# A change to a kernel

A Trainium2 kernel in raw Bass. Each change is traced through the code before it is run; then its result is given, and at the end why.

## The inputs

From the reference program:

~~~python
kernel_name = 'mk_xattn_ffn_d1_seqx_r2_d0a17a'
~~~

The reference program's inputs, by name, type and shape:

~~~text
x: float32 [4, 1024, 1024]
ctx_2048: float32 [4, 1024, 1024]
mask_Bx1xS2_ff0: float32 [4, 1, 1024]
L0_ffn_router_w: float32 [32, 1024]
L0_ffn_e_bias: float32 [32]
L0_ffn_W_gate: float32 [32, 1024, 512]
L0_ffn_W_up: float32 [32, 1024, 512]
L0_ffn_W_down: float32 [32, 512, 1024]
L0_ffn_shared_gate: float32 [1024, 1024]
L0_ffn_shared_up: float32 [1024, 1024]
L0_ffn_shared_down: float32 [1024, 1024]
~~~

## The kernel

This version passes the check below. Parts that the changes do not touch are left out, as marked.

~~~python
from contextlib import ExitStack
import numpy as np
import concourse.bass as bass
from concourse import mybir
ALU = mybir.AluOpType
ACT = mybir.ActivationFunctionType
AX = mybir.AxisListType
F32 = mybir.dt.float32
F16 = mybir.dt.float16
BF16 = mybir.dt.bfloat16
I32 = mybir.dt.int32
U32 = mybir.dt.uint32
P = 128
# ... lines 14 to 18 left out
X_SCALE = 2.0 ** 10
W_SCALE = 2.0 ** 4
H_SCALE = 2.0 ** -2
UP_PROJ = 1.0 / (X_SCALE * W_SCALE)
DOWN_PROJ = 1.0 / (H_SCALE * W_SCALE)
NO_SLOT = 1.0e6
ROUTED_SCALE = 2.5
def moe_kernel(nc, x, ctx_in, mask, router_t, e_bias, w_gate, w_up, w_down, sh_gate, sh_up, sh_down, out,
# ... lines 27 to 38 stand in the diff
    KD = D // P
    KS = SI // P
    KI = I // P
    BATCH_TILES = 8
    HALF = 512
    CH = 4
    XCHUNKS = T // (CH * P)
    CCHUNKS = XCHUNKS - 2
    COLS = 2 * E
    with ExitStack() as stack:
        def sb(name, shape, dt):
            return stack.enter_context(nc.sbuf_tensor(name, shape, dt))
        def sem(name):
            return stack.enter_context(nc.semaphore(name))
        W = sb("W", [P, 49152], F16)
        BIG = sb("BIG", [P, 24576], BF16)
        X = sb("X", [P, 2 * NT * D], F32)
        FR = sb("FR", [P, 4096], F32)
        XT = sb("XT", [P, 2 * KD * G], F16)
        HH = sb("HH", [P, 2 * KS * G], F16)
        SG = sb("SG", [P, 5 * G], F32)
        identf = sb("identf", [P, P], F32)
# ... lines 61 to 90 left out
        g_idx = sb("g_idx", [P, NT, 8], U32)
# ... lines 92 to 94 left out
        e_idx = sb("e_idx", [P, NT, 8], U32)
# ... lines 96 to 99 left out
        r_den = sb("r_den", [P, NT], F32)
        r_pos = sb("r_pos", [P, NT, TOPK], F32)
        r_ge = sb("r_ge", [P, NT, TOPK], F32)
        picks = sb("picks", [P, NT, E], BF16)
        cum = sb("cum", [P, E], F32)
# ... lines 105 to 116 stand in the diff
        SW = [[wview((2 * m + v) * 8192, 8, 1024) for v in range(2)] for m in range(3)]
        EW = [[[wview(b * 24576 + (2 * m + v) * 4096, KI if m == 2 else KD, D if m == 2 else I) for v in range(2)]
               for m in range(3)] for b in range(2)]
        p1_slot = [W[:, s * 8192:(s + 1) * 8192].bitcast(F32) for s in range(4)]
        sw_stage = [W[:, 32768 + 4096 * s:32768 + 4096 * (s + 1)].bitcast(F32) for s in range(4)]
# ... lines 122 to 125 left out
        mask_first = X[:, 3 * D:4 * D]
        M_main = BIG[:, 22528:24576].bitcast(F32)
        M_first = XT[:, :].bitcast(F32)
        ew_stage = [BIG[:, 4096 * m:4096 * (m + 1)].bitcast(F32) for m in range(6)]
        xbuf = [X[:, b * NT * D:(b + 1) * NT * D].rearrange("p (t d) -> p t d", t=NT) for b in range(2)]
        xn = [FR[:, j * D:(j + 1) * D] for j in range(NT)]
        xqT = FR[:, 2048:3072].bitcast(BF16).rearrange("p (k t) -> p k t", k=KD)
        xq = [FR[:, 3072 + 512 * j:3072 + 512 * (j + 1)].bitcast(BF16) for j in range(NT)]
        xT = [XT[:, v * KD * G:(v + 1) * KD * G].rearrange("p (k t) -> p k t", k=KD) for v in range(2)]
        hT = [HH[:, v * KS * G:(v + 1) * KS * G].rearrange("p (k t) -> p k t", k=KS) for v in range(2)]
        eT = [XT[:, v * KD * G:v * KD * G + KD * C].rearrange("p (k t) -> p k t", k=KD) for v in range(2)]
        ehT = [HH[:, v * KS * G:v * KS * G + KI * C].rearrange("p (k t) -> p k t", k=KI) for v in range(2)]
        sig = [SG[:, b * G:(b + 1) * G] for b in range(2)]
        h32 = [SG[:, (2 + b) * G:(3 + b) * G] for b in range(2)]
        gup = SG[:, 4 * G:5 * G]
# ... lines 141 to 155 stand in the diff
        ld_small = sem("ld_small")
        ld_first = [sem(f"ld_first{t}") for t in range(2 * CH)]
        ld_p1 = [sem(f"ld_p1_{s}") for s in range(4)]
        ld_c0 = [sem(f"ld_c0_{m}") for m in range(4)]
        ld_sw = [sem(f"ld_sw{s}") for s in range(7)]
        ld_x = [sem(f"ld_x{b}") for b in range(2)]
        ld_mask = sem("ld_mask")
        ld_ctx = [sem(f"ld_ctx{b}") for b in range(2)]
        ld_tab = sem("ld_tab")
        ld_ew = [sem(f"ld_ew{m}") for m in range(6)]
        ld_xg = [sem(f"ld_xg{b}") for b in range(2)]
        st_init = sem("st_init")
        st_xn = [sem(f"st_xn{j}") for j in range(NT)]
        st_out = [sem(f"st_out{b}") for b in range(2)]
        st_slot = sem("st_slot")
        st_y = [sem(f"st_y{b}") for b in range(2)]
        consts_ready = sem("consts_ready")
        pool_step = sem("pool_step")
        ve1_ready, rs1_ready, nb1_ready, ln1_done, p1_done = map(sem, ("ve1_ready", "rs1_ready", "nb1_ready", "ln1_done", "p1_done"))
        amax_ready, amax_all, scales_ready = map(sem, ("amax_ready", "amax_all", "scales_ready"))
        sw_hi, sw_lo, rw_hi, rw_lo = map(sem, ("sw_hi", "sw_lo", "rw_hi", "rw_lo"))
        pe_gu, pe_xq, pe_xa, pe_xt, pe_dn, pe_lg, pe_lt, pe_pos = map(
            sem, ("pe_gu", "pe_xq", "pe_xa", "pe_xt", "pe_dn", "pe_lg", "pe_lt", "pe_pos"))
        a_v, a_cv, a_xq, a_xn, a_xh, a_sig, a_hh, a_lg, a_sc = map(
            sem, ("a_v", "a_cv", "a_xq", "a_xn", "a_xh", "a_sig", "a_hh", "a_lg", "a_sc"))
        d_q, d_cq, d_x2, d_var, d_nb, d_xl, d_t, d_h, d_hl, d_out, d_picks, d_route, d_chain = map(
# ... lines 182 to 189 stand in the diff
                return
            eng.wait_ge(s, value)
        def settle(eng):
            eng.wait_ge(consts_ready, 2)
        def carry(engine, col):
            return engine.tensor_tensor(expo[:, col:col + 1], expo[:, 0:1], expo[:, 0:1], ALU.add)
        class Chain:
            def __init__(self, eng, s):
                self.eng, self.s, self.before, self.n = eng, s, 0, 0
            def do(self, ins):
                ins.then_inc(self.s, 1)
                self.n += 1
            def sync(self):
                self.eng.wait_ge(self.s, self.before + self.n)
            def link(self, ins):
                self.do(ins)
                self.sync()
            def close(self):
                self.before, self.n = self.before + self.n, 0
        SW_PIECES = [(m, k, 4, ih) for ih in range(2) for m in range(2) for k in (0, 4)]
        SW_PIECES += [(2, k, 2, nh) for nh in range(2) for k in (0, 2, 4, 6)]
        FIRST_SPLITS = [(4, 5), (6, 7), (), (), (), (8, 9), (10,), (11, 12), (13, 14, 15)]
        sw_dram = [sh_gate, sh_up, sh_down]
        def p1_loads(c):
            return c // 4 + (c % 4 > 1)
        def sw_slot(n):
# ... lines 216 to 221 stand in the diff
        @block.sync
        def _(sp):
            def p1_load(c):
                wait(sp, p1_done, c - 3)
                src, r = (x, c * CH * P) if c < XCHUNKS else (ctx_in, (c - XCHUNKS + 2) * CH * P)
                if c < 2:
                    for t in range(CH):
                        at = (c * CH + t) * P
                        sp.dma_start(p1_slot[c][:, t * D:(t + 1) * D], x[at:at + P, :]).then_inc(ld_first[c * CH + t], 16)
                    return
                sp.dma_start(p1_slot[c % 4].rearrange("p (t d) -> p t d", t=CH),
                             src[r:r + CH * P, :].rearrange("(t p) d -> p t d", p=P)).then_inc(ld_p1[c % 4], 16)
            def sw_load(n):
                s, stage = sw_slot(n)
                if n < 8:
                    wait(sp, sw_lo, n - 3)
                elif n < 11:
                    wait(sp, d_cq, n - 6)
                else:
                    wait(sp, sw_lo, n - 2)
# ... lines 242 to 245 left out
            def x_load(f, b):
                sp.dma_start(xbuf[b], rows(x, f * G, G).rearrange("(t p) d -> p t d", p=P)).then_inc(ld_x[b], 16)
            def ctx_load(t, slot):
                sp.dma_start(ctx_ring[slot], rows(ctx_in, t * P, P)).then_inc(ld_ctx[slot], 16)
            def mask_load(f):
                sp.dma_start(mask_first if isinstance(f, int) and f == 0 else mask_sb, rows(mask, f >> 2, 1).squeeze(0).partition_broadcast(P)).then_inc(ld_mask, 16)
            for c in range(XCHUNKS):
                p1_load(c)
                if c == 3:
                    sp.wait_ge(consts_ready, 2)
                    sp.dma_start(out[T:T + C, :].rearrange("(t p) d -> p t d", p=HC),
                                 zeros.rearrange("p (t d) -> p t d", t=2)).then_inc(st_init, 16)
                    sp.dma_start(slot_dram.rearrange("(e s) w -> e s w", e=E), slot_init).then_inc(st_init, 16)
# ... lines 259 to 271 left out
            def xn_stores(f):
                for j in range(NT):
                    wait(sp, a_xn, 2 * f + j + 1)
                    sp.dma_start(rows(xn_dram, f * G + j * P, P), xn[j]).then_inc(st_xn[j], 16)
            def group(g, r, front=True, ctx=2):
                first = isinstance(g, int) and g == 0
                if front:
                    if first:
                        wait(sp, p_xm, 2)
                    wait(sp, st_out[1 - r], (g + r) * 16)
                    x_load(g + 1, 1 - r)
                    wait(sp, p_xm, 2 * g + 2)
                    if first:
                        wait(sp, d_cq, 8)
# ... lines 286 to 289 left out
                if ctx == 2:
                    if not first:
                        wait(sp, d_cq, 2 * g + 9)
                        ctx_load(2 * g + 10, 0)
                    wait(sp, d_cq, 2 * g + (9 if first else 10))
# ... lines 295 to 297 left out
                if first:
                    wait(sp, d_cq, 10)
                    ctx_load(10, 0)
                for j in range(NT):
                    wait(sp, d_out, 4 * g + 2 * j + 2)
                    sp.dma_start(rows(out, g * G + j * P, P), xbuf[r][:, j, :]).then_inc(st_out[r], 16)
            xn_stores(0)
            group(0, 0)
            group(1, 1)
            with sp.Fori(1, 5) as pair:
                group(pair * 2, 0)
                group(pair * 2 + 1, 1)
# ... lines 310 to 329 stand in the diff
                    wait(sp, x_lo, e * 6 + (m - 5))
                    ew_load(e, m)
            sp.wait_ge(st_y[0], 16 * E)
            sp.wait_ge(st_y[1], 16 * E)
        @block.gpsimd
        def _(pool):
            gp = nc.gpsimd
            ch = Chain(pool, pool_step)
            ch.do(gp.memset(zeros, 0.0))
            ch.do(gp.iota(slot_init[:, :, 0], [[1, C]], base=T, channel_multiplier=0,
                          allow_small_or_imprecise_dtypes=True))
            ch.do(gp.memset(slot_init[:, :, 1], 0.0))
            ch.do(gp.memset(identf[:, :], 0.0))
            ch.do(gp.memset(tri[:, :], 1.0))
            ch.do(gp.memset(ones[:, :], 1.0))
            ch.do(gp.memset(sel[:, :], 0.0))
            ch.do(gp.memset(expo[:, :], -0.5))
            ch.do(gp.memset(cum[:, :], 0.0))
            ch.do(gp.memset(cumb[:, :], 0.0))
            ch.do(gp.iota(iota_e[:, :], [[1, E]], base=0, channel_multiplier=0, allow_small_or_imprecise_dtypes=True))
            ch.do(gp.iota(tokid[:, :], [[P, NT]], base=0, channel_multiplier=1, allow_small_or_imprecise_dtypes=True))
            ch.sync()
            ch.do(gp.affine_select(out=identf[:, :], in_=identf[:, :], compare_op=ALU.not_equal, fill=1.0, base=0,
                                   pattern=[[-1, P]], channel_multiplier=1))
            ch.do(gp.affine_select(out=tri[:, :], in_=tri[:, :], compare_op=ALU.is_gt, fill=0.0, base=0,
                                   pattern=[[1, P]], channel_multiplier=-1))
            for half in range(2):
# ... lines 357 to 362 stand in the diff
            for n in range(2):
                pool.wait_ge(amax_ready, n + 1)
                gp.partition_all_reduce(sc1[:, 4 * n + 1:4 * n + 2], sc1[:, 4 * n:4 * n + 1], P,
                                        bass.bass_isa.ReduceOp.max).then_inc(amax_all, 1)
            def pool_carry(before):
                wait(pool, p_carry, before)
                carry(gp, 2).then_inc(p_carry, 1)
            def add_mask(f, b):
                pool.wait_ge(ld_mask, 16 * f + 16)
                for j in range(NT):
                    pool.wait_ge(a_v, 2 * f + j + 1)
                    gp.tensor_tensor(xbuf[b][:, j, :], xbuf[b][:, j, :],
                                     mask_first if isinstance(f, int) and f == 0 else mask_sb, ALU.add).then_inc(p_xm, 1)
            def rstd2(f):
                wait(pool, a_xn, 2 * f)
                for j in range(NT):
                    pool.wait_ge(d_var, 2 * f + j + 1)
                    gp.tensor_tensor(rs2[:, j:j + 1], ve2[:, j:j + 1], expo[:, 0:1], ALU.pow).then_inc(p_rs, 1)
            def fill_slots(g):
                pool.wait_ge(d_route, g + 1)
                pool_carry(g)
                for m in range(NT * TOPK):
                    gp.indirect_dma_start(out=slot_dram[:, :],
                                          out_offset=bass.IndirectOffsetOnAxis(ap=dest[:, m:m + 1], axis=0),
                                          in_=payload[:, m, :], in_offset=None,
                                          bounds_check=E * C - 1, oob_is_err=False).then_inc(st_slot, 16)
# ... lines 389 to 395 left out
                fill_slots(g)
            group(0, 0)
            group(1, 1)
            with pool.Fori(1, 5) as pair:
                group(pair * 2, 0)
# ... lines 401 to 410 stand in the diff
            def cols(e):
                return bass.ds(e * 2, 2)
            def gather(e, b, step, carries):
# ... lines 414 to 434 stand in the diff
            pool.wait_ge(pe_xt, 4 * GROUPS)
            gather(0, 0, SLOT_STEPS + 1, GROUPS)
            gather(1, 1, SLOT_STEPS + 2, GROUPS + 1)
            for b in range(2):
                pool.wait_ge(st_out[b], 16 * GROUPS)
            def expert(e, b, more=True):
                if more:
                    steps, carries = e * 2 + (SLOT_STEPS + 2), e * 4 + (GROUPS + 2)
                    pool.wait_ge(x_xt, e * 3 + 3)
                    pool_carry(carries)
                    gather(e + 2, b, steps + 1, carries + 1)
                    steps, carries = steps + 1, carries + 2
                else:
                    steps = SLOT_STEPS + 2 + 2 * (E - 2) + (e - (E - 2))
                    carries = 4 * (E - 2) + GROUPS + 2 + 2 * (e - (E - 2))
                if b == 1:
                    pool.wait_ge(st_y[0], e * 16 + 16)
                else:
                    wait(pool, st_y[1], e * 16)
                pool_carry(carries)
                scatter(e, b, steps + 1, carries + 1)
# ... lines 456 to 465 left out
        def _(act):
            ac = nc.scalar
            def split_hi(n):
# ... lines 469 to 475 left out
                ac.activation(SW[m][0][:, k0:k0 + k, ih * 512:(ih + 1) * 512],
                              stage.rearrange("p (k i) -> p k i", k=k), ACT.Copy, scale=W_SCALE).then_inc(sw_hi, 1)
# ... lines 478 to 480 left out
            ac.activation(rw[:, :, 0:E], rw_f, ACT.Copy, scale=W_SCALE).then_inc(rw_hi, 1)
            for c in range(XCHUNKS):
                act.wait_ge(nb1_ready, c + 1)
                for t in range(CH):
                    at = p1_slot[c % 4][:, t * D:(t + 1) * D]
                    n = c * CH + t
                    ins = ac.activation(at, at, ACT.Identity, bias=b1[:, n:n + 1], scale=a1[:, n:n + 1])
                ins.then_inc(ln1_done, 1)
            def x_scaled(f, b):
                settle(act)
                act.wait_ge(ld_x[b], 16 * (f // 2 + 1) if isinstance(f, int) else (f - b) * 8 + 16)
                for j in range(NT):
# ... lines 493 to 496 left out
                    ac.activation(xn[j], xbuf[b][:, j, :], ACT.Identity, bias=b1[:, bass.ds(n, 1)],
                                  scale=a1[:, bass.ds(n, 1)]).then_inc(a_v, 1)
# ... lines 499 to 507 left out
            def ln2(f, b):
                for j in range(NT):
                    act.wait_ge(d_nb, 2 * f + j + 1)
                    ac.activation(xn[j], xbuf[b][:, j, :], ACT.Identity, bias=nb2[:, j:j + 1],
                                  scale=rs2[:, j:j + 1]).then_inc(a_xn, 1)
            def xt_hi(f):
                for j in range(NT):
                    for h in range(2):
                        act.wait_ge(pe_xt, 4 * f + 2 * j + h + 1)
                        ac.activation(xT[0][:, 4 * h:4 * h + 4, j * P:(j + 1) * P],
                                      PS[6 + h][:, :].rearrange("p (k t) -> p k t", k=4), ACT.Copy,
                                      scale=X_SCALE).then_inc(a_xh, 1)
# ... lines 520 to 533 left out
            def group(g, r, front=True, ctx=2, weights=None):
                first = isinstance(g, int) and g == 0
                for ic in range(KS):
# ... lines 537 to 541 left out
                    ac.activation(sig[ic % 2], PS[ic % 2][:, 0:G], ACT.Sigmoid, scale=UP_PROJ).then_inc(a_sig, 1)
# ... lines 543 to 545 left out
                    ac.activation(hT[0][:, ic, :], h32[ic % 2], ACT.Copy).then_inc(a_hh, 1)
                    if ic == 0:
                        act.wait_ge(pe_lg, g + 1)
                        ac.activation(lg[:, :], logit_ps, ACT.Copy, scale=UP_PROJ).then_inc(a_lg, 1)
# ... lines 550 to 577 left out
                group(pair * 2 + 1, 1)
            for g in range(10, GROUPS - 1):
                group(g, g % 2, ctx=max(12 - g, 0))
            def ew_hi(e, b, m, first=False):
                act.wait_ge(ld_ew[m], e * 16 + 16)
# ... lines 583 to 589 stand in the diff
                    stage = stage.rearrange("p (k i) -> p k i", k=4)
                else:
                    dst = EW[b][2][0][:, (m % 2) * 2:(m % 2) * 2 + 2, :]
                    stage = stage.rearrange("p (k i) -> p k i", k=2)
# ... lines 594 to 655 stand in the diff
                expert(pair * 2 + 1, 1)
            expert(E - 2, 0)
            expert(E - 1, 1, more=False)
        @block.vector
        def _(dve):
            ve = nc.vector
            ch = Chain(dve, d_chain)
            dve.wait_ge(consts_ready, 2)
            def abs_max(view, col):
                ins = ve.tensor_reduce(amax[:, col:col + 1], view, AX.X, ALU.max, apply_absolute_value=True)
                return ins
# ... lines 667 to 669 left out
            for c in range(XCHUNKS):
# ... lines 671 to 681 left out
                ve.tensor_scalar(ve1[:, :], mv1[:, :, 1], LN_EPS, None, ALU.add).then_inc(ve1_ready, 1)
                if c == 0:
                    dve.wait_ge(rw_hi, 1)
                    ve.scalar_tensor_tensor(out=rw[:, :, E:2 * E], in0=rw_f, scalar=W_SCALE, in1=rw[:, :, 0:E],
                                            op0=ALU.mult, op1=ALU.subtract).then_inc(rw_lo, 1)
# ... lines 687 to 689 left out
                ve.scalar_tensor_tensor(out=b1[:, c * CH:(c + 1) * CH], in0=mv1[:, :, 0], scalar=-1.0,
                                        in1=a1[:, c * CH:(c + 1) * CH], op0=ALU.mult, op1=ALU.mult).then_inc(nb1_ready, 1)
# ... lines 692 to 696 left out
            ve.tensor_reduce(sc1[:, 0:1], amax[:, 0:XCHUNKS], AX.X, ALU.max).then_inc(amax_ready, 1)
# ... lines 698 to 874 left out
            def group(g, r, front=True, ctx=2, weights=None):
                first = isinstance(g, int) and g == 0
                for ic in range(KS):
# ... lines 878 to 883 left out
                    ve.scalar_tensor_tensor(out=gup, in0=bank[:, G:2 * G], scalar=H_SCALE * UP_PROJ * UP_PROJ,
                                            in1=sig[ic % 2], op0=ALU.mult, op1=ALU.mult).then_inc(d_t, 1)
                    dve.wait_ge(d_t, n + 1)
                    wait(dve, a_hh, 8 * g + (ic - 1 if ic > 1 else 0))
                    ve.tensor_tensor(h32[ic % 2], gup, bank[:, 0:G], ALU.mult).then_inc(d_h, 1)
# ... lines 889 to 897 left out
                    ve.tensor_tensor(hT[1][:, ic, :], h32[ic % 2], hT[0][:, ic, :], ALU.subtract).then_inc(d_hl, 1)
# ... lines 899 to 932 left out
            base = ch.before - 2 * STEPS
            with dve.Fori(1, 5) as pair:
                for r in range(2):
                    ch.before, ch.n = pair * (2 * STEPS) + (base + r * STEPS), 0
                    group(pair * 2 + r, r)
                    assert ch.n == STEPS, ch.n
            ch.before, ch.n = base + 10 * STEPS, 0
            def ew_lo(e, b, m):
                dve.wait_ge(x_hi, e * 6 + (m + 1))
                stage = ew_stage[m]
                k = 4 if m < 4 else 2
                src = stage.rearrange("p (k i) -> p k i", k=k)
                cut = (slice(None), slice((m % 2) * k, (m % 2) * k + k), slice(None))
                hi, lo = EW[b][m // 2]
                ve.scalar_tensor_tensor(out=lo[cut], in0=src, scalar=W_SCALE, in1=hi[cut], op0=ALU.mult,
# ... lines 948 to 959 stand in the diff
                      weights=(lambda n: ew_lo(0, 0, n)) if last else None)
            ew_lo(0, 0, 4)
            et_lo(0)
            def expert(e, b, more=True):
                for ic in range(KI):
                    bank = PS[ic % 2]
                    dve.wait_ge(x_sig, e * 4 + (ic + 1))
                    ve.scalar_tensor_tensor(out=gup[:, 0:C], in0=bank[:, G:G + C], scalar=H_SCALE * UP_PROJ * UP_PROJ,
                                            in1=sig[ic % 2][:, 0:C], op0=ALU.mult, op1=ALU.mult).then_inc(x_t, 1)
                    dve.wait_ge(x_t, e * 4 + (ic + 1))
                    wait(dve, x_hh, e * 4 + (ic - 1 if ic > 1 else 0))
                    ve.tensor_tensor(h32[ic % 2][:, 0:C], gup[:, 0:C], bank[:, 0:C], ALU.mult).then_inc(x_h, 1)
                    dve.wait_ge(x_hh, e * 4 + (ic + 1))
                    ve.tensor_tensor(ehT[1][:, ic, :], h32[ic % 2][:, 0:C], ehT[0][:, ic, :],
                                     ALU.subtract).then_inc(x_hl, 1)
                    if ic == 0:
                        ew_lo(e, b, 5)
                    elif more and ic < 3:
                        ew_lo(e + 1, 1 - b, ic - 1)
                if more:
                    et_lo(e + 1)
                    for m in range(2, 5):
                        ew_lo(e + 1, 1 - b, m)
# ... lines 983 to 990 left out
        def _(pe):
            te = nc.tensor
            def product(out_ps, weights, data, chunks, cols, pieces=None):
                (whi, wlo), (xhi, xlo) = weights, data
                steps = [(a, b, k) for k in range(chunks) for a, b in ((whi, xhi), (whi, xlo), (wlo, xhi))]
                for n, (a, b, k) in enumerate(steps):
                    if pieces is not None and n in (0, len(steps) // 2):
                        pe.wait_ge(sw_lo, pieces + 1 + (n > 0))
                    ins = te.matmul(out_ps, a[:, k, cols], b[:, k, :], start=n == 0, stop=n == len(steps) - 1)
                return ins
            def down(out_ps, acts, weights, chunks, toks, cols, last_chunk=None):
                (hhi, hlo), (whi, wlo) = acts, weights
                steps = [(a, b, k) for k in range(chunks) for a, b in ((hhi, whi), (hhi, wlo), (hlo, whi))]
                for n, (a, b, k) in enumerate(steps):
                    if last_chunk and n == 3 * (chunks - 1):
                        pe.wait_ge(*last_chunk)
                    ins = te.matmul(out_ps, a[:, k, toks], b[:, k, cols], start=n == 0, stop=n == len(steps) - 1)
                return ins
            def xq_transpose(f):
                wait(pe, d_xl, 4 * f)
                for j in range(NT):
                    pe.wait_ge(d_q, 2 * f + j + 1)
                    bank = PS[6 + j][:, :].bitcast(BF16)
                    for k in range(KD):
                        ins = te.transpose(bank[:, k * P:(k + 1) * P], xq[j][:, k * P:(k + 1) * P], identb[:, :])
                    ins.then_inc(pe_xq, 1)
            def cross(f):
# ... lines 1018 to 1021 left out
                for j in range(NT):
                    pe.wait_ge(a_xq, 2 * f + j + 1)
                    for h in range(2):
                        if j:
                            pe.wait_ge(d_x2, 4 * f + h + 1)
                        for k in range(KD):
                            ctx_at = (batch & 1) * (8 * D) + (k * D + h * HALF)
                            ins = te.matmul(PS[2 + h][:, :], xqT[:, k, j * P:(j + 1) * P], BIG[:, bass.ds(ctx_at, HALF)],
                                            start=k == 0, stop=k == KD - 1)
                        ins.then_inc(pe_xa, 1)
            def cross_first():
                pe.wait_ge(a_xq, 2)
                for k in range(KD):
                    if k % 2 == 0:
                        pe.wait_ge(d_cq, k + 2)
                    for j in range(NT):
                        for h in range(2):
                            ins = te.matmul(PS[2 + 2 * j + h][:, :], xqT[:, k, j * P:(j + 1) * P],
# ... lines 1040 to 1043 left out
            def xt_transpose(f, j):
                pe.wait_ge(a_xn, 2 * f + j + 1)
                for h in range(2):
# ... lines 1047 to 1050 left out
                    for k in range(4):
                        ins = te.transpose(PS[6 + h][:, k * P:(k + 1) * P], xn[j][:, (4 * h + k) * P:(4 * h + k + 1) * P],
                                           identf[:, :])
                    ins.then_inc(pe_xt, 1)
            def group(g, r, front=True):
                pe.wait_ge(d_xl, 4 * g + 4)
                for ic in range(KS):
                    first = isinstance(g, int) and g == 0 and ic % 4 == 0
                    wait(pe, d_h, 8 * g + (ic - 1 if ic > 1 else 0))
                    cols = slice(ic * P, (ic + 1) * P)
                    product(PS[ic % 2][:, 0:G], SW[0], xT, KD, cols, ic if first else None)
                    product(PS[ic % 2][:, G:2 * G], SW[1], xT, KD, cols, ic + 2 if first else None).then_inc(pe_gu, 1)
                    if ic == 0:
                        pe.wait_ge(d_x2, 4 * g + 4)
                        for k in range(KD):
                            for v in range(2):
                                ins = te.matmul(logit_ps, rw[:, k, :], xT[v][:, k, :], start=k + v == 0,
                                                stop=k == KD - 1 and v == 1)
                        ins.then_inc(pe_lg, 1)
                    if ic == 1:
                        pe.wait_ge(a_lg, g + 1)
                        for j in range(NT):
                            ins = te.matmul(score_ps[:, j * E:(j + 1) * E], lg[:, j * P:(j + 1) * P], sel[:, :],
                                            start=True, stop=True)
                        ins.then_inc(pe_lt, 1)
                    if ic == 5:
# ... lines 1077 to 1083 left out
                        te.matmul(pos_ps[:, 1, :], ones[:, :], cumb[:, :], start=False, stop=True).then_inc(pe_pos, 1)
# ... lines 1085 to 1089 left out
                for u in range(4):
# ... lines 1091 to 1096 left out
                    down(PS[4 + u % 2][:, :], hT, SW[2], KS, slice(j * P, (j + 1) * P),
                         slice(h * HALF, (h + 1) * HALF),
                         last_chunk=(d_hl, 8 * g + 8) if u == 0 else None).then_inc(pe_dn, 1)
            pe.wait_ge(consts_ready, 2)
# ... lines 1101 to 1106 left out
            group(1, 1)
            with pe.Fori(1, 5) as pair:
                group(pair * 2, 0)
                group(pair * 2 + 1, 1)
            for g in range(10, GROUPS):
# ... lines 1112 to 1140 stand in the diff
                    wait(pe, x_h, e * 4 + (ic - 1 if ic > 1 else 0))
# ... lines 1142 to 1170 stand in the diff
                expert(pair * 2 + 1, 1)
            expert(E - 2, 0)
            expert(E - 1, 1, more=False)
GROUP_STEPS = 62
def kernel(**inputs):
    import concourse.bacc as bacc
# ... lines 1177 to 1191 stand in the diff
    }
    nc = bacc.Bacc("TRN2", target_bir_lowering=False, num_devices=1)
    arrays, args = {}, []
    for name, v in data.items():
        v = np.ascontiguousarray(v)
        arrays[f"in_{name}"] = v
        args.append(nc.dram_tensor(f"in_{name}", v.shape, mybir.dt.from_np(v.dtype), kind="ExternalInput").ap())
    args.append(nc.dram_tensor("out_rows", (T + 160, D), F32, kind="ExternalOutput").ap())
    args.append(nc.dram_tensor("xn_rows", (T, D), F32).ap())
    args.append(nc.dram_tensor("slots", (32 * 160, 2), F32).ap())
    moe_kernel(nc, *args)
    r = run_bass_kernel_spmd(nc, [arrays], core_ids=[0])
    return r.results[0]["out_rows"][:T].reshape(4, 1024, 1024)
~~~

## The check

Each version is built for the chip and then run in the instruction-level simulator with its race detector on. The run must end, and the outputs must be finite and agree with the reference within bounds. A version can fail by a data race, a semaphore race, a deadlock, NaN or inf, wrong values, a read of memory that it has not written, or a refusal by the build. The simulator fills memory that was never written with NaN and refuses most reads of bytes that still belong to an earlier tile.

## Change 1, to the kernel above

~~~diff
--- before.py
+++ after.py
@@ -27,12 +27,15 @@
                xn_dram, slot_dram):
     T, D = x.shape
     E = router_t.shape[1]
-    I = w_gate.shape[1]
     SI = sh_gate.shape[1]
+    I = SI // 2
     TOPK, NGRP, TOPG = 4, 8, 3
     EPG = E // NGRP
     C = -(-(5 * T) // (4 * E))
     HC = C // 2
+    TC = C - P
+    TQ = P // TC
+    TD = D // TQ
     G = 256
     NT = G // P
     GROUPS = T // G
@@ -105,12 +108,14 @@
         cumb = sb("cumb", [P, E], BF16)
         dest = sb("dest", [P, NT * TOPK], U32)
         payload = sb("payload", [P, NT * TOPK, 2], F32)
-        tab = sb("tab", [HC, COLS, 2], F32)
-        gidx = sb("gidx", [HC, COLS], U32)
-        sidx = sb("sidx", [HC, COLS], U32)
-        wts = sb("wts", [HC, COLS], F32)
-        gix = sb("gix", [HC, 4], U32)
-        six = sb("six", [HC, 4], U32)
+        tab = sb("tab", [P, E, 2, 2], F32)
+        tok = sb("tok", [P, E], F32)
+        quarter = sb("quarter", [P, 1], F32)
+        gidx = sb("gidx", [P, COLS], U32)
+        sidx = sb("sidx", [P, COLS], U32)
+        wts = sb("wts", [P, 3 * E], F32)
+        gix = sb("gix", [P, 4], U32)
+        six = sb("six", [P, 4], U32)
         PS = [stack.enter_context(nc.psum_tensor(f"ps{i}", [P, 512], F32)) for i in range(8)]
         def wview(at, k, n):
             return W[:, at:at + k * n].rearrange("p (k n) -> p k n", k=k)
@@ -141,15 +146,14 @@
         rw_f = SG[:, 0:KD * E].rearrange("p (k e) -> p k e", k=KD)
         zeros = HH[0:HC, :].bitcast(F32)
         slot_init = FR[0:E, 0:2 * C].rearrange("p (s w) -> p s w", s=C)
-        ybuf = [X[0:HC, b * 2048:(b + 1) * 2048].rearrange("p (t d) -> p t d", t=2) for b in range(2)]
-        xg = [FR[0:HC, b * 2048:(b + 1) * 2048].rearrange("p (t d) -> p t d", t=2) for b in range(2)]
-        yT = [HH[:, h * KS * G + KI * C:h * KS * G + KI * C + 8 * C].bitcast(F32).rearrange("p (k t) -> p k t", k=4)
-              for h in range(2)]
-        DOWN_BANKS = (4, 5, 7, 4)
-        ROW_BANKS = (2, 3, 6, 7)
-        DOWN_ORDER = [(q, 0, k) for q in range(3) for k in range(KI - 1)]
-        for q in range(4):
-            DOWN_ORDER += [(q, 0, k) for k in range(KI - 1 if q < 3 else 0, KI)] + [(q, 1, k) for k in range(KI)]
+        ybuf = [X[:, b * 2048:b * 2048 + D] for b in range(2)]
+        ytail = [X[:, b * 2048 + D:b * 2048 + D + TD] for b in range(2)]
+        xg = [FR[:, b * 2048:b * 2048 + D] for b in range(2)]
+        xgt = [FR[:, b * 2048 + D:b * 2048 + D + TD] for b in range(2)]
+        et_tail = PS[6][:, 0:KD * TC]
+        dn_tail = PS[7][:, 0:TD]
+        out_quarters = out.rearrange("t (c d) -> (t c) d", c=TQ)
+        xn_quarters = xn_dram.rearrange("t (c d) -> (t c) d", c=TQ)
         logit_ps = PS[2][0:2 * E, 0:G]
         score_ps = PS[3][:, 0:NT * E]
         pos_ps = PS[3][:, 64:64 + NT * E].rearrange("p (t e) -> p t e", t=NT)
@@ -182,8 +186,8 @@
             sem, ("d_q", "d_cq", "d_x2", "d_var", "d_nb", "d_xl", "d_t", "d_h", "d_hl", "d_out", "d_picks",
                   "d_route", "d_chain"))
         p_xm, p_rs, p_carry = map(sem, ("p_xm", "p_rs", "p_carry"))
-        x_gu, x_xt, x_dn, x_yt, x_tr, x_hi, x_lo, x_sig, x_hh, x_xh, x_y, x_t, x_h, x_hl, x_xl = map(
-            sem, ("x_gu", "x_xt", "x_dn", "x_yt", "x_tr", "x_hi", "x_lo", "x_sig", "x_hh", "x_xh", "x_y", "x_t", "x_h",
+        x_gu, x_xt, x_dn, x_hi, x_lo, x_sig, x_hh, x_xh, x_y, x_t, x_h, x_hl, x_xl = map(
+            sem, ("x_gu", "x_xt", "x_dn", "x_hi", "x_lo", "x_sig", "x_hh", "x_xh", "x_y", "x_t", "x_h",
                   "x_hl", "x_xl"))
         def wait(eng, s, value):
             if isinstance(value, int) and value <= 0:
@@ -216,6 +220,10 @@
             return (n % 4, sw_stage[n % 4]) if n < 8 else (4 + (n - 8) % 3, sd_stage[(n - 8) % 3])
         def sw_uses(n):
             return n // 4 + 1 if n < 8 else (n - 8) // 3 + 1
+        def et_part(view, s):
+            return view[:, 4 * s:4 * s + 4, 0:P] if s < 2 else view[:, :, P:C]
+        def et_bank(s):
+            return (PS[2 + s][:, :] if s < 2 else et_tail).rearrange("p (k t) -> p k t", k=4 if s < 2 else KD)
         def rows(dram, start, count):
             return dram[bass.ds(start, count), :]
         block = stack.enter_context(nc.Block())
@@ -310,20 +318,18 @@
             for g in range(10, GROUPS - 1):
                 group(g, g % 2, ctx=max(12 - g, 0))
             def ew_load(e, m):
-                if m < 4:
-                    src = rows((w_gate, w_up)[m // 2], e * D + (m % 2) * 512, 512)
-                    dst = ew_stage[m].rearrange("p (k i) -> p k i", k=4)
-                else:
-                    src = rows(w_down, e * I + (m % 2) * 256, 256)
-                    dst = ew_stage[m].rearrange("p (k i) -> p k i", k=2)
-                sp.dma_start(dst, src.rearrange("(k p) i -> p k i", p=P)).then_inc(ld_ew[m], 16)
+                src = rows((w_gate, w_up, w_down)[m // 2], (e * 2 + m % 2) * P, P)
+                sp.dma_start(ew_stage[m], src).then_inc(ld_ew[m], 16)
             sp.wait_ge(pe_xa, 4 * GROUPS)
             sp.wait_ge(p_xm, 2 * GROUPS)
             for m in range(6):
                 ew_load(0, m)
             sp.wait_ge(st_slot, 16 * NT * TOPK * GROUPS)
             with nc.allow_non_contiguous_dma(reason="the slot table is read once"):
-                sp.dma_start(tab[:, :, :], slot_dram.rearrange("(c p) w -> p c w", p=HC)).then_inc(ld_tab, 16)
+                slots = slot_dram.rearrange("(e s) w -> s e w", e=E)
+                sp.dma_start(tab[:, :, 0, :], slots[0:P]).then_inc(ld_tab, 16)
+                for c in range(TQ):
+                    sp.dma_start(tab[c * TC:(c + 1) * TC, :, 1, :], slots[P:C]).then_inc(ld_tab, 16)
             group(GROUPS - 1, 1, front=False, ctx=0)
             with sp.Fori(1, E) as e:
                 for m in range(6):
@@ -357,6 +363,9 @@
                 ch.link(gp.affine_select(out=sel[:, :], in_=sel[:, :], compare_op=ALU.not_equal, fill=1.0,
                                          base=-E * half, pattern=[[-1, E]], channel_multiplier=1))
             gp.tensor_copy(identb[:, :], identf[:, :]).then_inc(consts_ready, 2)
+            pool.wait_ge(consts_ready, 2)
+            for c in range(TQ):
+                ch.link(gp.memset(quarter[c * TC:(c + 1) * TC, :], float(c)))
             for c in range(XCHUNKS):
                 pool.wait_ge(ve1_ready, c + 1)
                 gp.tensor_tensor(a1[:, c * CH:(c + 1) * CH], ve1[:, :], expo[:, 0:CH], ALU.pow).then_inc(rs1_ready, 1)
@@ -401,10 +410,18 @@
                 group(pair * 2 + 1, 1)
             for g in range(10, GROUPS):
                 group(g, g % 2, front=g < GROUPS - 1)
-            pool.wait_ge(ld_tab, 16)
-            ch.do(gp.tensor_scalar(gidx[:, :], tab[:, :, 0], float(T - 1), None, ALU.min))
-            ch.do(gp.tensor_copy(sidx[:, :], tab[:, :, 0]))
-            ch.do(gp.tensor_scalar(wts[:, :], tab[:, :, 1], DOWN_PROJ, None, ALU.mult))
+            pool.wait_ge(ld_tab, 16 * (1 + TQ))
+            tail = lambda view: view.rearrange("p (e u) -> p e u", u=2)[:, :, 1]
+            main = lambda view: view.rearrange("p (e u) -> p e u", u=2)[:, :, 0]
+            ch.link(gp.tensor_scalar(tok[:, :], tab[:, :, 1, 0], float(T - 1), None, ALU.min))
+            ch.do(gp.tensor_scalar(main(gidx[:, :]), tab[:, :, 0, 0], float(T - 1), None, ALU.min))
+            ch.do(gp.tensor_scalar(tail(gidx[:, :]), tok[:, :], float(TQ), quarter[:, 0:1], ALU.mult, ALU.add))
+            ch.do(gp.tensor_copy(main(sidx[:, :]), tab[:, :, 0, 0]))
+            ch.do(gp.tensor_scalar(tail(sidx[:, :]), tab[:, :, 1, 0], float(TQ), quarter[:, 0:1], ALU.mult, ALU.add))
+            wts_cols = wts[:, :].rearrange("p (e u) -> p e u", u=3)
+            ch.do(gp.tensor_scalar(wts_cols[:, :, 0:2], tab[:, :, 0, 1].unsqueeze(2).to_broadcast([P, E, 2]), DOWN_PROJ, None,
+                                   ALU.mult))
+            ch.do(gp.tensor_scalar(wts_cols[:, :, 2], tab[:, :, 1, 1], DOWN_PROJ, None, ALU.mult))
             ch.sync()
             ch.close()
             SLOT_STEPS = ch.before
@@ -414,21 +431,19 @@
                 gp.tensor_copy(gix[:, 2 * b:2 * b + 2], gidx[:, cols(e)]).then_inc(pool_step, 1)
                 pool.wait_ge(pool_step, step)
                 pool_carry(carries)
-                for blk in range(2):
-                    gp.indirect_dma_start(out=xg[b][:, blk, :], out_offset=None, in_=xn_dram[:, :],
-                                          in_offset=bass.IndirectOffsetOnAxis(ap=gix[:, 2 * b + blk:2 * b + blk + 1],
-                                                                              axis=0),
-                                          bounds_check=T - 1, oob_is_err=False).then_inc(ld_xg[b], 16)
+                for dst, src, u in ((xg[b], xn_dram, 0), (xgt[b], xn_quarters, 1)):
+                    gp.indirect_dma_start(out=dst, out_offset=None, in_=src[:, :],
+                                          in_offset=bass.IndirectOffsetOnAxis(ap=gix[:, 2 * b + u:2 * b + u + 1], axis=0),
+                                          bounds_check=src.shape[0] - 1, oob_is_err=False).then_inc(ld_xg[b], 16)
             def scatter(e, b, step, carries):
                 gp.tensor_copy(six[:, 2 * b:2 * b + 2], sidx[:, cols(e)]).then_inc(pool_step, 1)
                 pool.wait_ge(pool_step, step)
-                pool.wait_ge(x_y, e * 4 + 4)
+                pool.wait_ge(x_y, e * 3 + 3)
                 pool_carry(carries)
-                for blk in range(2):
-                    gp.indirect_dma_start(out=out[:, :],
-                                          out_offset=bass.IndirectOffsetOnAxis(ap=six[:, 2 * b + blk:2 * b + blk + 1],
-                                                                               axis=0),
-                                          in_=ybuf[b][:, blk, :], in_offset=None, bounds_check=T + C - 1,
+                for src, dst, u in ((ybuf[b], out, 0), (ytail[b], out_quarters, 1)):
+                    gp.indirect_dma_start(out=dst[:, :],
+                                          out_offset=bass.IndirectOffsetOnAxis(ap=six[:, 2 * b + u:2 * b + u + 1], axis=0),
+                                          in_=src, in_offset=None, bounds_check=(T + C) * (TQ if u else 1) - 1,
                                           oob_is_err=True, compute_op=ALU.add).then_inc(st_y[b], 16)
             for j in range(NT):
                 pool.wait_ge(st_xn[j], 16 * GROUPS)
@@ -583,7 +598,7 @@
                 if first and m == 0:
                     act.wait_ge(pe_gu, 8 * GROUPS)
                 if not first:
-                    wait(act, x_gu if m < 4 else x_dn, e * 4 - 4)
+                    wait(act, x_gu if m < 4 else x_dn, e * 4 - 4 if m < 4 else e * 3 - 3)
                 stage = ew_stage[m]
                 if m < 4:
                     dst = EW[b][m // 2][0][:, (m % 2) * 4:(m % 2) * 4 + 4, :]
@@ -594,62 +609,42 @@
                 ac.activation(dst, stage, ACT.Copy, scale=W_SCALE).then_inc(x_hi, 1)
             def et_hi(e):
                 for s in range(3):
-                    k = 3 if s < 2 else 2
                     act.wait_ge(x_xt, e * 3 + (s + 1))
-                    ac.activation(eT[0][:, 3 * s:3 * s + k, :],
-                                  PS[(2, 3, 6)[s]][:, 0:k * C].rearrange("p (k t) -> p k t", k=k), ACT.Copy,
-                                  scale=X_SCALE).then_inc(x_xh, 1)
+                    ac.activation(et_part(eT[0], s), et_bank(s), ACT.Copy, scale=X_SCALE).then_inc(x_xh, 1)
             group(GROUPS - 1, 1, front=False, ctx=0,
                   weights=lambda: [ew_hi(0, 0, m, first=True) for m in range(6)])
             et_hi(0)
             act.wait_ge(pe_dn, 4 * GROUPS)
             for b in range(2):
                 act.wait_ge(st_out[b], 16 * GROUPS)
-            def product_out(e, q):
-                act.wait_ge(x_dn, e * 4 + (q + 1))
-                wait(act, x_tr, e * 4)
-                ac.activation(yT[q // 2][:, 2 * (q % 2):2 * (q % 2) + 2, :],
-                              PS[DOWN_BANKS[q]][:, 0:2 * C].rearrange("p (k t) -> p k t", k=2),
-                              ACT.Copy).then_inc(x_yt, 1)
             def rows_out(e, b, u):
-                hf, blk = u // 2, u % 2
                 settle(act)
                 if u == 0:
                     wait(act, st_y[b], (e - b) * 16)
-                act.wait_ge(x_tr, e * 4 + (u + 1))
-                ac.activation(ybuf[b][:, blk, hf * HALF:(hf + 1) * HALF], PS[ROW_BANKS[u]][0:HC, :], ACT.Copy,
-                              scale=wts[:, bass.ds(e * 2 + blk, 1)]).then_inc(x_y, 1)
-            def expert(e, b, before=True, more=True):
+                act.wait_ge(x_dn, e * 3 + (u + 1))
+                dst = ybuf[b][:, u * HALF:(u + 1) * HALF] if u < 2 else ytail[b]
+                ac.activation(dst, PS[4 + u][:, :] if u < 2 else dn_tail, ACT.Copy,
+                              scale=wts[:, bass.ds(e * 3 + u, 1)]).then_inc(x_y, 1)
+            def expert(e, b, more=True):
                 for ic in range(KI):
                     act.wait_ge(x_gu, e * 4 + (ic + 1))
                     wait(act, x_t, e * 4 + (ic - 1 if ic > 1 else 0))
                     ac.activation(sig[ic % 2][:, 0:C], PS[ic % 2][:, 0:C], ACT.Sigmoid, scale=UP_PROJ).then_inc(x_sig, 1)
                     act.wait_ge(x_h, e * 4 + (ic + 1))
                     if ic == 0:
-                        wait(act, x_dn, e * 4)
+                        wait(act, x_dn, e * 3)
                     ac.activation(ehT[0][:, ic, :], h32[ic % 2][:, 0:C], ACT.Copy).then_inc(x_hh, 1)
-                    if ic == 0 and before:
-                        for u in (2, 3):
-                            rows_out(e - 1, 1 - b, u)
                     if more and ic < 3:
                         ew_hi(e + 1, 1 - b, ic)
                 if more:
                     et_hi(e + 1)
                     ew_hi(e + 1, 1 - b, 3)
-                product_out(e, 0)
-                product_out(e, 1)
-                product_out(e, 2)
-                if more:
                     ew_hi(e + 1, 1 - b, 4)
-                product_out(e, 3)
-                for u in (0, 1):
+                for u in range(3):
                     rows_out(e, b, u)
                 if more:
                     ew_hi(e + 1, 1 - b, 5)
-                else:
-                    for u in (2, 3):
-                        rows_out(e, b, u)
-            expert(0, 0, before=False)
+            expert(0, 0)
             expert(1, 1)
             with act.Fori(1, E // 2 - 1) as pair:
                 expert(pair * 2, 0)
@@ -948,12 +943,9 @@
                                         op1=ALU.subtract).then_inc(x_lo, 1)
             def et_lo(e):
                 for s in range(3):
-                    k = 3 if s < 2 else 2
                     dve.wait_ge(x_xh, e * 3 + (s + 1))
-                    ve.scalar_tensor_tensor(out=eT[1][:, 3 * s:3 * s + k, :],
-                                            in0=PS[(2, 3, 6)[s]][:, 0:k * C].rearrange("p (k t) -> p k t", k=k),
-                                            scalar=X_SCALE, in1=eT[0][:, 3 * s:3 * s + k, :], op0=ALU.mult,
-                                            op1=ALU.subtract).then_inc(x_xl, 1)
+                    ve.scalar_tensor_tensor(out=et_part(eT[1], s), in0=et_bank(s), scalar=X_SCALE,
+                                            in1=et_part(eT[0], s), op0=ALU.mult, op1=ALU.subtract).then_inc(x_xl, 1)
             for g in range(10, GROUPS):
                 last = g == GROUPS - 1
                 group(g, g % 2, front=not last, ctx=max(12 - g, 0),
@@ -1112,29 +1104,21 @@
                 group(g, g % 2, front=g < GROUPS - 1)
             def et_transpose(e, b):
                 pe.wait_ge(ld_xg[b], (e - b) * 16 + 32)
-                for s in range(3):
-                    for k in range(3 if s < 2 else 2):
-                        for blk in range(2):
-                            kk = 3 * s + k
-                            ins = te.transpose(PS[(2, 3, 6)[s]][:, k * C + blk * HC:k * C + (blk + 1) * HC],
-                                               xg[b][:, blk, kk * P:(kk + 1) * P], identf[0:HC, 0:HC])
+                for s in range(2):
+                    for k in range(4):
+                        ins = te.transpose(PS[2 + s][:, k * P:(k + 1) * P], xg[b][:, (4 * s + k) * P:(4 * s + k + 1) * P],
+                                           identf[:, :])
                     ins.then_inc(x_xt, 1)
+                quarters = et_tail.rearrange("p (c q t) -> p q c t", c=TQ, q=2)
+                for q in range(2):
+                    ins = te.transpose(quarters[:, q], xgt[b][:, q * P:(q + 1) * P], identf[:, :])
+                ins.then_inc(x_xt, 1)
             pe.wait_ge(a_lg, GROUPS)
             pe.wait_ge(d_route, GROUPS)
             et_transpose(0, 0)
             pe.wait_ge(d_h, 8 * GROUPS)
             pe.wait_ge(d_out, 4 * GROUPS)
-            def rows_transpose(e, hf, after=None):
-                pe.wait_ge(x_yt, e * 4 + (2 * hf + 2))
-                for blk in range(2):
-                    u = 2 * hf + blk
-                    if u < 3:
-                        pe.wait_ge(x_xl, after * 3 + (u + 1))
-                    for k in range(4):
-                        ins = te.transpose(PS[ROW_BANKS[u]][0:HC, k * P:(k + 1) * P],
-                                           yT[hf][:, k, blk * HC:(blk + 1) * HC], identf[:, :])
-                    ins.then_inc(x_tr, 1)
-            def expert(e, b, before=True, more=True):
+            def expert(e, b, more=True):
                 pe.wait_ge(x_lo, e * 6 + 4)
                 pe.wait_ge(x_xl, e * 3 + 3)
                 for ic in range(KI):
@@ -1142,29 +1126,29 @@
                     cols = slice(ic * P, (ic + 1) * P)
                     product(PS[ic % 2][:, 0:C], EW[b][0], eT, KD, cols)
                     product(PS[ic % 2][:, G:G + C], EW[b][1], eT, KD, cols).then_inc(x_gu, 1)
-                    if ic == 0 and before:
-                        rows_transpose(e - 1, 1, after=e)
-                wait(pe, x_y, e * 4)
                 if more:
                     et_transpose(e + 1, 1 - b)
                 pe.wait_ge(x_lo, e * 6 + 6)
                 pe.wait_ge(x_hl, e * 4 + 3)
+                wait(pe, x_y, e * 3)
                 (whi, wlo), (hhi, hlo) = EW[b][2], ehT
-                for n, (q, c, k) in enumerate(DOWN_ORDER):
-                    if n == DOWN_ORDER.index((0, 0, KI - 1)):
+                passes = ((hhi, whi), (hhi, wlo), (hlo, whi))
+                for h, ks in ((0, range(KI - 1)), (1, range(KI - 1)), (0, (KI - 1,)), (1, (KI - 1,))):
+                    if h == 0 and ks[0] == KI - 1:
                         pe.wait_ge(x_hl, e * 4 + 4)
-                    if c == k == 0:
-                        wait(pe, x_yt, e * 4 + (1 if q == 3 else 0))
-                    cols = slice((2 * q + c) * P, (2 * q + c + 1) * P)
-                    for w, h in ((whi, hhi), (whi, hlo), (wlo, hhi)):
-                        ins = te.matmul(PS[DOWN_BANKS[q]][:, c * C:(c + 1) * C], w[:, k, cols], h[:, k, :],
-                                        start=k == 0 and w is whi and h is hhi, stop=k == KI - 1 and w is wlo)
-                    if c == 1 and k == KI - 1:
+                    for k in ks:
+                        for n, (a, w) in enumerate(passes):
+                            ins = te.matmul(PS[4 + h][:, :], a[:, k, 0:P], w[:, k, h * HALF:(h + 1) * HALF],
+                                            start=k == 0 and n == 0, stop=k == KI - 1 and n == 2)
+                    if ks[0] == KI - 1:
                         ins.then_inc(x_dn, 1)
-                rows_transpose(e, 0, after=e + 1 if more else e)
-                if not more:
-                    rows_transpose(e, 1, after=e)
-            expert(0, 0, before=False)
+                for k in range(KI):
+                    for n, (a, w) in enumerate(passes):
+                        for c in range(TQ):
+                            ins = te.matmul(dn_tail[c * TC:(c + 1) * TC, :], a[:, k, P:C], w[:, k, c * TD:(c + 1) * TD],
+                                            start=k == 0 and n == 0, stop=k == KI - 1 and n == 2)
+                ins.then_inc(x_dn, 1)
+            expert(0, 0)
             expert(1, 1)
             with pe.Fori(1, E // 2 - 1) as pair:
                 expert(pair * 2, 0)
@@ -1177,15 +1161,18 @@
     from concourse.bass_utils import run_bass_kernel_spmd
     a = {k: np.asarray(v) for k, v in inputs.items()}
     T, D = 4096, 1024
+    def pieces(w):
+        e, rows, cols = w.shape
+        return w.reshape(e, 2, rows // 256, 128, cols).transpose(0, 1, 3, 2, 4).reshape(e * 256, rows // 256 * cols)
     data = {
         "x": a["x"].reshape(T, D),
         "ctx_in": a["ctx_2048"].reshape(T, D),
         "mask": a["mask_Bx1xS2_ff0"].reshape(4, D),
         "router_t": a["L0_ffn_router_w"].T,
         "e_bias": a["L0_ffn_e_bias"],
-        "w_gate": a["L0_ffn_W_gate"].reshape(32 * 1024, 512),
-        "w_up": a["L0_ffn_W_up"].reshape(32 * 1024, 512),
-        "w_down": a["L0_ffn_W_down"].reshape(32 * 512, 1024),
+        "w_gate": pieces(a["L0_ffn_W_gate"]),
+        "w_up": pieces(a["L0_ffn_W_up"]),
+        "w_down": pieces(a["L0_ffn_W_down"]),
         "sh_gate": a["L0_ffn_shared_gate"].T,
         "sh_up": a["L0_ffn_shared_up"].T,
         "sh_down": a["L0_ffn_shared_down"].T,
~~~

### Trace

1. Hunks in order, with T=4096, D=1024, E=32, SI=1024, C=160.
- Constants: I=512, TC=32, TQ=4, TD=256.
- Tables: `tab` [128,32,2,2], new `tok` and `quarter`, `wts` [128,96], indices on 128 partitions.
- Views: `ybuf`, `ytail` in X; `xg`, `xgt` in FR; `et_tail` in PS6; `dn_tail` in PS7; quarter-row views of `out` and `xn_dram`.
- Semaphores `x_yt` and `x_tr` are removed.
- `et_part`, `et_bank` are new.
- SP: flat `ew_load`; five `tab` loads on `ld_tab`.
- Pool: `quarter` memsets; table arithmetic; gather and scatter as main plus tail; `x_y` at 3 per expert.
- ACT: `x_dn` at 3 per expert; `et_hi`; `product_out` removed; `rows_out` reads PS4, PS5, PS7; `ew_hi(4)` moves earlier.
- DVE: `et_lo`.
- PE: `et_transpose`; `rows_transpose` removed; new down product; the `x_y` wait moves.
- Host: `pieces`.

2. Weights. `pieces` turns (32,1024,512) into (e,2,4,128,512), then (e,2,128,4,512), then 8192×2048. `w_down` (32,512,1024) becomes (e,2,128,2,1024), also 8192×2048. Row `(e*2+m%2)*P` for e=31, m=5 is 8064, ending at 8192. `ew_stage[m]` is 4096 bf16, that is 2048 fp32, read as (k i) with k=4 or 2. The layouts agree.

3. Tables. Five DMAs of 16 meet `wait_ge(ld_tab, 16 * (1 + TQ))` = 80; no partial value is waited on. The destinations are disjoint: index 0 on all partitions, index 1 on four 32-partition blocks, so all of `tab` is written. `quarter` is written by four `ch.link` memsets, each followed by its wait, long before its read. `tok` is linked before `tail(gidx)` reads it. The remaining `ch.do` instructions write disjoint elements and are synced. `SLOT_STEPS = ch.before` is taken after `ch.close()`, so the longer chain is counted. All operands are SBUF, as GpSimd requires.

4. Indices. Partition p = 32c+t holds slot 128+t with `quarter` = c. The largest tail gather index is 4095·4+3 = 16383, equal to `src.shape[0]-1`. Empty slots carry T+s, so the largest tail scatter index is 4255·4+3 = 17023, equal to `(T+C)*TQ-1`. Are scatter indices unique within one DMA? 4·token+c is unique for distinct tokens, and empty slots have distinct rows T+s, zeroed by the `st_init` store. Main and tail name different slots, hence different rows. `wts` columns 3e and 3e+1 hold the main weight and 3e+2 the tail weight, matching `ds(e*3+u, 1)`; the last is 95.

5. Tail transpose. `xgt` partition (c,t) holds columns 256c to 256c+255 of token t. Slice q is therefore D-chunk 2c+q. The view "p (c q t) -> p q c t" puts output column (c,t) at (2c+q)·32+t, which `et_bank(2)` reads as k=2c+q, t. Both q together fill 0:256. Elements are fp32, so the pairing hazard of 2-byte transposes does not arise, and the second transpose clears bits, not data. How the builder treats a [128,4,32] transpose output is not decided by any printed line.

6. The removed `wait(pe, x_y, e*4)` before `et_transpose(e+1)`. It guarded row banks 2, 3, 6, 7 against `rows_out`, which no longer reads 2, 3 or 6. Their remaining readers are `et_hi(e)` and `et_lo(e)`. `pe.wait_ge(x_xl, e*3+3)` at the top of `expert` follows all three `et_lo` reads, each of which waited on `x_xh`. DVE reads bank s only after `x_xh` reaches e·3+s+1, while ACT has moved to another bank, so no two engines share a bank. The removed `x_yt` and `x_tr` waits guarded only `yT` and those banks.

7. Down product. PS4 gets k=0..2, PS5 gets k=0..2, then k=3 on each, with `start` only at k=0, n=0. The groups are in separate banks. Increments give `x_dn` = 3e+1 (PS4), 3e+2 (PS5), 3e+3 (PS7): 1,2,3 for e=0; 46,47,48 for e=15; 94,95,96 for e=31. `rows_out` waits 3e+u+1 and reads a bank PE has left. `wait(pe, x_y, e*3)` keeps expert e off banks 4, 5, 7 until the three reads of e−1 are done. For e=0, `d_out` at `4*GROUPS` covers 4 and 5, and `d_xl` at 4g+4 in the last group covers the transpose readers of 7.

8. Four groups in PS7. Each c issues `start=True` at k=0, n=0. Does one clear another's bits? The Trainium skill, "PSUM — Partial Sum Buffer", states that the cleared region is the bank times the quadrants written, and that groups in different quadrants are independent. Outputs are partitions 0, 32, 64, 96, 32 each, one quadrant apiece. All use the full 128 rows, so these are column tiles, not row tiles. The Trainium skill, "TensorE: Matmul & The Clock Gate", lists 0/32/64/96 as tile positions and reports a 4×4 packing; it also notes a quadrant-3 limitation in the XBUS table. The stated position rule admits c=3. Values: partition (c,t) receives columns 256c onward for token 128+t, the layout the tail scatter uses.

9. Buffer reuse.
- `ehT[0]`: `wait(act, x_dn, e*3)` follows the tail matmuls of e−1; `ehT[1]` follows through `x_hh`.
- `EW[1-b][2]`: `ew_hi(e+1, ·, 4)` waits 3(e+1)−3 = 3e, the end of expert e−1, last user of that buffer.
- `ybuf`, `ytail`: two scatters add 32 to `st_y[b]`; e=2 waits 32, e=31 waits 480, and the final count is 512 = `16*E`.
- `xg`, `xgt`: two gathers add 32; `ld_xg` waits 32 at e=0 and 512 at e=31. The refill waits `x_xt` 3e+3, which includes the tail transposes.
- The views now span 128 partitions of FR 0:1280 and 2048:3328, inside the column ranges that the `st_xn` and `pe_xt` waits release. Clamped indices make the gathers write every byte that is read.
- The scatter waits `x_y` 3e+3.

10. Progress. ACT now runs `et_hi(e+1)`, `ew_hi(3)`, `ew_hi(4)` before `rows_out(e)`. `et_hi(e+1)` needs gather e+1, which Pool issues after `x_xt` 3e and the scatter of e−2. `ew_hi(e+1,4)` needs SP past `x_lo` 6e+5, which is `ew_lo(e,4)` from the previous trip. PE's `x_lo` 6e+6 comes from `ew_lo(e,5)` at ic=0, after `ew_hi(e,5)` at the end of e−1. `x_hi` stays in order 0..5. None of these depends on `rows_out(e)`, so there is no cycle. DVE lines 983 to 990 and Pool lines 456 onward are left out.

11. Weighing. SBUF grows by under 1 KiB per partition. Counts, bounds, layouts and bank hand-overs all close. The riskiest new access is the PS7 write by four column tiles, closed by one quadrant per group and by `wait(pe, x_y, e * 3)`. The residual risk is a build refusal of the partition-96 output or of the strided transpose output. The forecast is a pass.

Verdict before the run: it passes the check (chance of passing: 57 in 100).

### Result

The version passed the check. It also gave the right result on a Trainium2 chip.

## Why change 1 passed

A near version failed with a data race:

~~~text
RaceCondition: Serialization hazard (Pool instruction with Q7 core 2 writing SBUF partitions 32-47 then Pool instruction with Q7 core 0 writing SBUF partitions 32-47): the earlier instruction is Pool instruction #9 and engine Pool is only synchronized with Pool instructions through #4 when the current instruction issues; two Q7 cores both reading, or both writing, the same 16 SBUF partitions at the same time can corrupt data and hang the Pool engine (seen on trn2 hardware). Make the Pool engine wait for the earlier instruction's completion before it issues the current one.
Earlier instruction:
[cut]
~~~

From that version to this one:

~~~diff
--- before.py
+++ after.py
@@ -347,6 +347,4 @@
             ch.do(gp.memset(slot_init[:, :, 1], 0.0))
             ch.do(gp.memset(identf[:, :], 0.0))
-            for c in range(TQ):
-                ch.do(gp.memset(quarter[c * TC:(c + 1) * TC, :], float(c)))
             ch.do(gp.memset(tri[:, :], 1.0))
             ch.do(gp.memset(ones[:, :], 1.0))
@@ -366,4 +364,7 @@
                                          base=-E * half, pattern=[[-1, E]], channel_multiplier=1))
             gp.tensor_copy(identb[:, :], identf[:, :]).then_inc(consts_ready, 2)
+            pool.wait_ge(consts_ready, 2)
+            for c in range(TQ):
+                ch.link(gp.memset(quarter[c * TC:(c + 1) * TC, :], float(c)))
             for c in range(XCHUNKS):
                 pool.wait_ge(ve1_ready, c + 1)
~~~

The most fragile addition is `quarter`, written by four GpSimd memsets that start at partitions 0, 32, 64 and 96. In a Pool compute instruction the Q7 cores are counted from the operand's start partition, so for c=1 core 0 writes partitions 32-47; in an instruction that starts at partition 0, core 2 writes them. The rule comes from the message: two Q7 cores must not write the same 16 SBUF partitions at once, even in different tensors, so Pool must wait for the earlier instruction. The Trainium skill, "GPSIMD Engine Reference", agrees that consecutive Pool instructions are no barrier between cores.

The near version issued the memsets with `ch.do`, without waits, directly after `gp.memset(identf[:, :], 0.0)`. The message names core 2, then core 0, on partitions 32-47: core 0 there is the c=1 memset. The earlier instruction is cut from the message; of the printed ones before it, the `zeros` and `identf` memsets reach those partitions through core 2.

This version closes both sides. `pool.wait_ge(consts_ready, 2)` waits for the `identb` copy, which was issued after links that waited for all earlier chain steps. Each `ch.link` waits for its memset, so the `a1` power instruction issues after the fourth has completed. The other printed Pool compute instructions start at partition 0, where each core keeps its own partitions; that protected the unsynchronised `ch.do` run. The near version on a chip: not run.

The trace in hindsight. No single step decided it: steps 6, 7, 9 and 10 closed the semaphore counts and bank hand-overs. One sentence of step 6 is false: the removed `x_yt` wait in PE's down product also guarded `DOWN_BANKS` (4, 5, 7) against `product_out`, so the removed waits did not guard only `yT` and banks 2, 3, 6, 7. It did no harm, since `wait(pe, x_y, e * 3)` now guards those banks, as step 7 shows. Step 3 checked `quarter` only as a write before a read; it noted the links but never saw the core hazard or `pool.wait_ge(consts_ready, 2)`, and step 11 ranked the PS7 write above it. Step 10 rested on left-out DVE and Pool lines; step 5 left the builder's treatment open. The build and the chip run settle both doubts of step 11: the partition-96 `dn_tail` output and the strided transpose output were accepted and gave right values.

To carry over. When a change adds a GpSimd compute instruction whose operand starts at a partition other than 0, check that Pool waits for the completion of the Pool instruction before it and of this one before the next, even where the tensors differ.
